# A change to a kernel

A Trainium2 kernel in raw Bass. Each change is traced through the code before it is run; then its result is given, and at the end why.

## The inputs

From the reference program:

~~~python
kernel_name = 'mk_gnn_ffn_d2_gnn_r8_99e1e2'
~~~

The reference program's inputs, by name, type and shape:

~~~text
x: float32 [1250, 512]
src: int32 [20000]
dst: int32 [20000]
L0_gnn_W: float32 [512, 1536]
L0_ffn_gate_w: float32 [512, 8]
L0_ffn_w1: float32 [8, 512, 256]
L0_ffn_w2: float32 [8, 256, 256]
L0_ffn_w3: float32 [8, 256, 512]
L0_ffn_n1: float32 [8, 256]
L0_ffn_n2: float32 [8, 256]
L1_gnn_W: float32 [512, 512]
L1_gnn_b: float32 [512]
L1_gnn_gamma: float32 [512]
L1_gnn_beta: float32 [512]
L1_ffn_w_gating: float32 [512, 6]
L1_ffn_gamma: float32 [512]
L1_ffn_w1: float32 [6, 512, 256]
L1_ffn_w2: float32 [6, 256, 512]
~~~

## The kernel

This version passes the check below. Parts that the changes do not touch are left out, as marked.

~~~python
from contextlib import ExitStack
import concourse.bass as bass
from concourse import mybir
F32 = mybir.dt.float32
BF16 = mybir.dt.bfloat16
I32 = mybir.dt.int32
U32 = mybir.dt.uint32
U16 = mybir.dt.uint16
ALU = mybir.AluOpType
ACT = mybir.ActivationFunctionType
X_AXIS = mybir.AxisListType.X
N, E = 1250, 20000
P, T = 125, 10
D, C = 512, 4
HEADS, DH = 8, 64
EP, ET = 125, 160
HALF = N // 2
# ... lines 18 to 21 left out
NEG = -1.0e30
# ... lines 23 to 25 left out
MT0 = (K0 * N + E0 * (TM - 1)) // TM
E1, H1 = 6, 256
MT1 = (N + E1 * (TM - 1)) // TM
LANES = 3
LN_EPS, RMS_EPS, GATE_EPS = 1e-5, 1e-6, 1e-9
assert E == EP * ET and N == P * T and MT0 % LANES == 0 and MT1 % LANES == 0
# ... lines 32 to 37 stand in the diff
def gnn_moe_kernel(nc, x, src, dst, L0_gnn_W, L0_ffn_gate_w, L0_ffn_w1, L0_ffn_w2, L0_ffn_w3,
                   L0_ffn_n1, L0_ffn_n2, L1_gnn_W, L1_gnn_b, L1_gnn_gamma, L1_gnn_beta,
                   L1_ffn_w_gating, L1_ffn_gamma, L1_ffn_w1, L1_ffn_w2, out):
    counts_d = nc.dram_tensor("counts_d", (N, N), F32).ap()
    logs_d = nc.dram_tensor("logs_d", (N, N), F32).ap()
    slots0_d = nc.dram_tensor("slots0_d", (MT0 * TM, D), F32).ap()
    slots1_d = nc.dram_tensor("slots1_d", (MT1 * TM, D), F32).ap()
    made0_d = nc.dram_tensor("made0_d", (MT0 * TM, D), F32).ap()
    made1_d = nc.dram_tensor("made1_d", (MT1 * TM, D), F32).ap()
    with ExitStack() as ctx:
        def sb(name, shape, dt=F32):
            return ctx.enter_context(nc.sbuf_tensor(name, shape, dt))
        def sem(name):
            return ctx.enter_context(nc.semaphore(name))
        X = sb("X", [P, T, D])
        XN = sb("XN", [P, T, D])
        XT = sb("XT", [128, C, N])
        R_W = sb("R_W", [128, 6144])
        R_B = sb("R_B", [128, 22500])
        R_A = sb("R_A", [128, 7680])
        Wqkv = R_W[:, :].rearrange("p (c n) -> p c n", c=C)
# ... lines 59 to 68 stand in the diff
        iota_dst = R_B[0:EP, 1820:1820 + 64].bitcast(U16)[:, 0:P]
        raw_idx = R_B[0:80, 2000:2500].bitcast(I32).rearrange("p (k e) -> p k e", k=2)
        idx_f = R_B[0:80, 2500:3250].rearrange("p (k e) -> p k e", k=3)
        src_f = R_B[0:80, 3250:3500]
        upper = R_B[0:80, 3500:3750]
        span_diag = R_B[0:80, 3750:4070].rearrange("p (k q) -> p k q", k=4)
        span_tmp = R_B[0:T, 4100:4100 + 5 * ET].rearrange("p (k t) -> p k t", k=5)
        packed = R_A[0:P, 0:HALF].bitcast(I32)
        unpacked = R_A[0:P, 650:650 + N].bitcast(I32)
        CT = R_A[0:P, 1900:1900 + N]
        lnCT = R_A[0:P, 3150:3150 + N]
        penalty = R_A[0:P, 4400:4400 + N]
        stage = R_A[0:P, 5650:5650 + N].rearrange("p (i n) -> p i n", i=T)
        idxT = R_B[0:EP, 6300:6300 + 3 * ET].rearrange("p (k t) -> p k t", k=3)
        win = R_B[0:EP, 6800:6800 + 3 * GEN_WIN].rearrange("p (k t) -> p k t", k=3)
        zero_rows = R_B[:, 7000:7512]
        ln_stage = R_B[0:P, 12500:12500 + N].rearrange("p (i n) -> p i n", i=T)
        sumCT = R_B[0:P, 5000:5000 + N]
        W1E = R_B[:, 0:8192].rearrange("p (e n) -> p e n", e=E0)
        W2E = R_B[:, 8192:12288].rearrange("p (e n) -> p e n", e=E0)
        W3E = R_B[:, 14308:22500].rearrange("p (e n) -> p e n", e=E0)
        N1B = R_W[:, 0:2048]
        N2B = R_W[:, 2048:4096]
        WG = R_W[:, 4096:6144].rearrange("p (c n) -> p c n", c=C)
        def lane(off, n):
            return [R_A[:, 2560 * k + off:2560 * k + off + n] for k in range(LANES)]
# ... lines 95 to 97 left out
        CS_B = XN[:, :, :].rearrange("p i d -> p (i d)")[:, 0:C * N].rearrange("p (i n) -> p i n", i=C)
        CS_C = R_B[0:P, 10000:10000 + (T - 2 * C) * N].rearrange("p (i n) -> p i n", i=T - 2 * C)
        counts_of = [part[:, i, :] for part, n in ((CS_A, C), (CS_B, C), (CS_C, T - 2 * C)) for i in range(n)]
        HS = [R_B[0:P, 12544 + D * i:12544 + D * i + D] for i in range(T)]
        BIAS, GAMMA, BETA = (R_B[:, 6144 + 512 * k:6656 + 512 * k] for k in range(3))
        AGG = [R_A[0:P, 512 * k:512 * k + 512] for k in range(2)]
        AGT = [R_A[:, 1024 + 512 * k:1536 + 512 * k].rearrange("p (c n) -> p c n", c=C) for k in range(2)]
        HG = [R_A[0:P, 2048 + 512 * k:2560 + 512 * k] for k in range(2)]
        XM = [R_W[0:P, D * i:D * i + D] for i in range(8)] + [R_A[0:P, 3072 + D * k:3072 + D * k + D] for k in range(2)]
        W1B = R_B[:, 0:6144].rearrange("p (e n) -> p e n", e=E1)
        GAM1 = R_B[:, 7680:8192]
# ... lines 109 to 118 stand in the diff
        ctl_f = sb("ctl_f", [1, 32])
        ctl = sb("ctl", [1, 32], I32)
        deg_in = sb("deg_in", [P, T])
        deg_part = sb("deg_part", [P, T])
        deg_out = sb("deg_out", [P, T])
        has_edge = sb("has_edge", [P, T])
# ... lines 125 to 133 stand in the diff
        half_pow = sb("half_pow", [128, T])
        before = sb("before", [128, 128])
        ones = sb("ones", [128, 128])
        gate_w = sb("gate_w", [128, C, 8])
        logits = R_A[0:P, 6900:6980].rearrange("p (a b) -> p a b", a=10)
        top = R_A[0:P, 6980:7060].rearrange("p (a b) -> p a b", a=10)
        top_i = R_A[0:P, 7060:7140].bitcast(U32).rearrange("p (a b) -> p a b", a=10)
        pick = R_A[0:P, 7140:7160].rearrange("p (a b) -> p a b", a=10)
        iota8 = sb("iota8", [P, 8])
        iotaT = sb("iotaT", [1, MT0])
        mask = R_A[0:P, 7160:7400].rearrange("p (a b c) -> p a b c", a=3, b=10)
        place = R_A[0:128, 7400:7480].rearrange("p (a b) -> p a b", a=10)
        cnt = sb("cnt", [128, 5, 8])
        cnt_i = sb("cnt_i", [128, 8], I32)
        owner = R_B[0:1, 12288:12288 + 8 * MT0].rearrange("p (t e) -> p t e", e=8)
# ... lines 149 to 153 left out
        sq = [R_B[:, 12544 + H0 * k:12544 + H0 * k + H0] for k in range(LANES)]
        ssum = sb("ssum", [128, LANES])
        rms = sb("rms", [128, LANES])
        ps = ctx.enter_context(nc.psum_tensor("ps", [128, 8 * 512], F32))
        def bank(b, rows=128, cols=512, off=0):
            return ps[0:rows, 512 * b + off:512 * b + off + cols]
        normed = [XN[:, i, :] for i in range(T)]
        names = """x_in edges_in w_in wg_in consts zero_made zeros_out
            idx_step idx_turned span_step diag_made span_sums ctl_sums ctl_ready
            win_made hot slots_free gen_win gen_hot gen_free gen_step
# ... lines 164 to 177 stand in the diff
            out_done pool_chain rows_added degi_made"""
        s = {n: sem(n) for n in names.split()}
        rows_in = [sem(f"rows_in{k}") for k in range(T)]
# ... lines 181 to 187 stand in the diff
        z_in = [s["z_in0"], s["z_in1"], s["z_in2"]]
        yy_out = [s["yy_out0"], s["yy_out1"], s["yy_out2"]]
        @block.sync
        def _(sp):
            sp.dma_start(raw_idx[:, 0, :], dst.rearrange("(q e) -> q e", q=80)).then_inc(S("edges_in"), 16)
            sp.dma_start(raw_idx[:, 1, :], src.rearrange("(q e) -> q e", q=80)).then_inc(S("edges_in"), 16)
            sp.dma_start(X[:, :, :], x.rearrange("(i p) d -> p i d", p=P)).then_inc(S("x_in"), 16)
# ... lines 195 to 197 left out
            for d, n in ((slots0_d, MT0), (slots1_d, MT1)):
                sp.dma_start(d.rearrange("(t p) d -> p t d", p=TM),
                             zero_rows.unsqueeze(1).to_broadcast([TM, n, D])).then_inc(S("zeros_out"), 16)
            def store_counts(b):
                sp.wait_ge(S("ct_moved"), 3 * b + 3)
                sp.dma_start(counts_d[:, bass.ds(b * P, P)].rearrange("(i p) d -> p i d", p=P),
                             stage).then_inc(S("counts_out"), 16)
                sp.wait_ge(S("lnct_moved"), 3 * b + 3)
                sp.dma_start(logs_d[:, bass.ds(b * P, P)].rearrange("(i p) d -> p i d", p=P),
# ... lines 207 to 230 stand in the diff
                             L0_ffn_w1[e].rearrange("(c p) n -> p c n", c=C)).then_inc(S("w1e_in"), 16)
            for n_, dest in ((L0_ffn_n1, N1B), (L0_ffn_n2, N2B)):
                sp.dma_start(dest, n_.rearrange("e h -> (e h)").partition_broadcast(128)).then_inc(S("nrm_in"), 16)
            for e in range(E0):
# ... lines 235 to 237 left out
            def mix_loads(slots, made, groups, ins, turned, outs, moved, meanwhile=None):
                def load(t, k, wait):
                    if wait is not None:
                        sp.wait_ge(turned, wait)
                    sp.dma_start(xs[k][:, :], slots[bass.ds(t * TM, TM), :]).then_inc(ins[k], 16)
                def store(t, k, g):
                    sp.wait_ge(moved, g * LANES + k + 1)
                    sp.dma_start(made[bass.ds(t * TM, TM), :], ys[k][:, :]).then_inc(outs[k], 16)
                for k in range(LANES):
                    load(k, k, None)
                with sp.Fori(0, groups - 1) as g:
# ... lines 249 to 257 left out
            sp.wait_ge(S("counts_out"), 16 * T)
            sp.dma_start(CS_A, counts_d[0:C * P, :].rearrange("(i p) d -> p i d", p=P)).then_inc(S("counts_in"), 16)
# ... lines 260 to 266 left out
            sp.dma_start(CS_C, counts_d[2 * C * P:N, :].rearrange("(i p) d -> p i d", p=P)).then_inc(S("counts_in"), 16)
# ... lines 268 to 283 left out
            for i in range(T):
                sp.wait_ge(S("x_stored"), i + 1)
                sp.dma_start(out[P * i:P * i + P, :], X[:, i, :]).then_inc(S("out_done"), 16)
# ... lines 287 to 289 left out
        def _(pe):
# ... lines 291 to 315 left out
            def count_window(g0, tiles, buf, *sems):
                count_group(g0, buf, *sems, first=True)
                with pe.Fori(1, tiles // GROUP - 1) as k:
                    count_group(g0 + k * GROUP, buf, *sems)
                count_group(g0 + (tiles - GROUP), buf, *sems, last=True)
# ... lines 321 to 380 left out
            for part in (1, 0):
                for j in range(4):
                    for q, (a, z) in enumerate(PIECES):
                        above_zero(pe, S("qk_moved"), n - 3)
                        for c in range(C):
                            w = part * D + j * 128
                            ins = pe.matmul(bank(2 + n % 4, 128, z - a), Wqkv[:, c, w:w + 128], XT[:, c, a:z],
                                            start=c == 0, stop=c == C - 1)
                        ins.then_inc(S("qk_made"), 1)
                        n += 1
            for i in range(T):
                above_zero(pe, S("v_moved"), i - 1)
                for c in range(C):
                    ins = pe.matmul(bank(i % 2, P), XT[:, c, i * P:i * P + P], Wqkv[:, c, 2 * D:3 * D],
                                    start=c == 0, stop=c == C - 1)
# ... lines 396 to 443 stand in the diff
                pe.matmul(bank(3, P, 8 * T), before[0:P, 0:P], m, start=True, stop=True)
                pe.matmul(bank(3, 128, 8 * T, 128), ones[0:P, :], m, start=True, stop=True,
                          skip_group_check=True).then_inc(made, 1)
# ... lines 447 to 453 left out
            def turn_lane(k, bk, source, n, turned, rows_=TM):
                for c in range(n):
                    ins = pe.transpose(bank(bk, 128, rows_, c * rows_), source[:, c * 128:c * 128 + 128],
                                       ident[0:rows_, 0:rows_])
                ins.then_inc(turned, 1)
            def expert_product(k, bk, lhs, weights, e, n, width, made):
                for c in range(n):
                    ins = pe.matmul(bank(bk, TM, width), lhs[:, c * TM:c * TM + TM],
                                    weights.rearrange("p e n -> p (e n)")[:, bass.ds(e * (n * width) + c * width, width)],
# ... lines 463 to 550 left out
        def _(act):
# ... lines 552 to 587 left out
            with act.Else():
                counts_and_logs(0)
                with act.Fori(1, T) as b:
# ... lines 591 to 594 left out
            def move_rows(n0):
                for i in range(T):
                    act.wait_ge(S("xt_turned"), n0 + i + 1)
                    act.activation(XT[:, :, i * P:i * P + P],
                                   bank(i % 2, 128, C * P).rearrange("p (c n) -> p c n", c=C), ACT.Copy)\
# ... lines 600 to 603 left out
            for part in (1, 0):
                for j in range(4):
                    for q, (a, z) in enumerate(PIECES):
                        act.wait_ge(S("qk_made"), n + 1)
# ... lines 608 to 651 stand in the diff
            def mix0(g):
                lanes_ = range(LANES)
                for k in lanes_:
                    act.wait_ge(S("xs_turned"), g * LANES + k + 1)
                    act.activation(xsT[k], bank(2 * k), ACT.Copy).then_inc(S("xs_moved"), 1)
# ... lines 657 to 659 left out
                for k in lanes_:
                    act.wait_ge(S("h1_turned"), g * LANES + k + 1)
                    act.activation(hT[k], bank(2 * k, 128, 256), ACT.Copy).then_inc(S("h1_moved"), 1)
# ... lines 663 to 665 left out
                for k in lanes_:
                    act.wait_ge(S("h2_turned"), g * LANES + k + 1)
                    act.activation(hT[k], bank(2 * k, 128, 256), ACT.Copy).then_inc(S("h2_moved"), 1)
            with act.Fori(0, MT0 // LANES) as g:
                mix0(g)
            for j in range(T):
# ... lines 672 to 676 left out
                if j:
                    act.wait_ge(S("hg_shift"), j)
                    act.activation(HG[1 - b], HG[1 - b], ACT.Gelu).then_inc(S("hg_gelu"), 1)
            act.wait_ge(S("hg_shift"), T)
            act.activation(HG[1], HG[1], ACT.Gelu).then_inc(S("hg_gelu"), 1)
            move_rows(2 * T)
            act.wait_ge(S("g1_step"), 3)
            act.activation(logits[:, :, 0:E1], logits[:, :, 0:E1], ACT.Exp).then_inc(S("g1_exp"), 1)
            def mix1(g):
                lanes_ = range(LANES)
                for k in lanes_:
                    act.wait_ge(S("z_turned"), g * LANES + k + 1)
                    act.activation(xsT[k], bank(2 * k), ACT.Copy).then_inc(S("z_moved"), 1)
# ... lines 690 to 692 left out
                for k in lanes_:
                    act.wait_ge(S("gg_turned"), g * LANES + k + 1)
                    act.activation(hT[k], bank(2 * k, 128, 256), ACT.Copy).then_inc(S("gg_moved"), 1)
# ... lines 696 to 698 left out
        def _(pool):
# ... lines 700 to 705 left out
            pool.memset(ident[:, :], 0.0)
# ... lines 707 to 722 left out
            pool.affine_select(out=ident[:, :], in_=ident[:, :], compare_op=ALU.not_equal, fill=1.0, base=0,
                               pattern=[[-1, 128]], channel_multiplier=1).then_inc(S("consts"), 1)
            def rstd_all(waited, n, eps, made):
                pool.wait_ge(waited, n)
# ... lines 727 to 747 stand in the diff
            pool.wait_ge(S("xn_made"), 2 * T)
            for k in range(K0):
                for i in range(T):
                    pool.indirect_dma_start(slots0_d, bass.IndirectOffsetOnAxis(ap=slot[:, k, i:i + 1], axis=0),
                                            XN[:, i, :], None).then_inc(S("rows_out"), 16)
            pool.wait_ge(S("deg_out_made"), T)
            link(pool.tensor_scalar(inv_in[:, :], deg_in[:, :], 1.0, None, ALU.max))
            link(pool.tensor_scalar(inv_out[:, :], deg_out[:, :], 1.0, None, ALU.max))
# ... lines 756 to 760 left out
            with pool.Fori(0, MT0 // LANES) as g:
# ... lines 762 to 768 left out
            def rstd_tile(waited, n, i, scale, made):
# ... lines 770 to 774 left out
                else:
                    link(pool.tensor_tensor(r, r, half_pow[0:P, 0:1], ALU.pow))
                    pool.tensor_tensor(r, r, scale, ALU.mult).then_inc(made, 1)
# ... lines 778 to 780 left out
                    rstd_tile(S("ln_stat"), 2 * T + n + 1, n, inv_out[:, n:n + 1], S("ln_rstd"))
# ... lines 782 to 786 left out
                rstd_tile(S("ln_stat"), 3 * T + 2 * j + 1, j, None, S("ln_rstd"))
                rstd_tile(S("ln_stat"), 3 * T + 2 * j + 2, j, None, S("ln_rstd"))
# ... lines 789 to 791 left out
                rstd_tile(S("hg_stat"), j + 1, j, None, S("hg_rstd"))
# ... lines 793 to 796 left out
            for i in range(T):
                pool.indirect_dma_start(slots1_d, bass.IndirectOffsetOnAxis(ap=slot[:, 0, i:i + 1], axis=0),
                                        XN[:, i, :], None).then_inc(S("rows1_out"), 16)
# ... lines 800 to 807 left out
        def _(dve):
# ... lines 809 to 835 left out
            least, greatest = bank(7, T, ET), bank(7, T, ET, ET)
# ... lines 837 to 854 left out
            def row_stats(source, i):
                link(dve.bn_stats(stats[0:P, i, :], source[:, i, :]))
                dve.bn_aggr(mv[0:P, i, :], stats[0:P, i, :]).then_inc(S("ln_stat"), 1)
# ... lines 858 to 860 left out
            def layer_norm_rows(n, source, scale=None):
                dve.wait_ge(S("ln_rstd"), n)
                for i in range(T):
                    if scale is None:
                        dve.tensor_scalar(XN[:, i, :], source[:, i, :], mv[0:P, i, 0:1], rstd[0:P, i:i + 1],
                                          ALU.subtract, ALU.mult).then_inc(S("xn_made"), 1)
# ... lines 867 to 881 left out
            def floor_one(b):
                dve.wait_ge(S("ct_made"), b + 1)
                dve.tensor_scalar(lnCT, CT, 1.0, None, ALU.max).then_inc(S("max_made"), 1)
                dve.tensor_scalar(penalty, CT, 0.5, NEG, ALU.is_lt, ALU.mult).then_inc(S("pen_made"), 1)
            def log_counts(b):
                dve.wait_ge(S("ln_made"), b + 1)
                dve.wait_ge(S("pen_made"), b + 1)
                dve.tensor_tensor(lnCT, lnCT, penalty, ALU.add).then_inc(S("lnct_made"), 1)
            def hot_group(g0, w0, hot, free):
                for k in range(GROUP):
                    dve.wait_ge(free, g0 + k + 1)
                    dve.tensor_scalar(oh_dst[:, k, :], iota_dst, win[:, 0, w0 + k:w0 + k + 1], None, ALU.is_equal)
                    dve.tensor_scalar(oh_src[:, k, :], iota_src, win[:, 1, w0 + k:w0 + k + 1],
                                      win[:, 2, w0 + k:w0 + k + 1], ALU.is_equal, ALU.mult).then_inc(hot, 1)
            def make_window(b, start, tiles, made, n):
                off = tile_off[0:EP, bass.ds(b, 1)] if not isinstance(b, int) else tile_off[0:EP, b:b + 1]
                dve.tensor_scalar(win[:, 0, 0:tiles], idxT[:, 0, bass.ds(start, tiles)], off, None, ALU.subtract)
                dve.tensor_copy(win[:, 1:3, 0:tiles], idxT[:, 1:3, bass.ds(start, tiles)]).then_inc(made, 1)
# ... lines 900 to 920 left out
            with dve.Else():
                NW = ET // GEN_WIN
                with dve.Fori(0, T) as b:
                    for w in range(NW):
# ... lines 925 to 934 left out
                        gstep(dve.tensor_copy(packed, ps[0:P, 0:HALF]), 1)
                        gstep(dve.tensor_scalar(unpacked[:, 0:HALF], packed, 2 ** SHIFT - 1, None, ALU.bitwise_and), 2)
                        gstep(dve.tensor_scalar(unpacked[:, HALF:N], packed, SHIFT, None, ALU.logical_shift_right), 3)
                        if w == 0:
                            dve.tensor_copy(sumCT, unpacked).then_inc(S("gen_fold"), 1)
                        else:
                            dve.tensor_tensor(sumCT, sumCT, unpacked, ALU.add).then_inc(S("gen_fold"), 1)
# ... lines 942 to 950 left out
            for i in range(T):
                dve.wait_ge(S("v_turned"), i + 1)
                if i == 0:
# ... lines 954 to 1015 stand in the diff
                    ins = dve.max(top[:, i, :], logits[:, i, :])
                link(ins)
                for i in range(T):
                    ins = dve.max_index(top_i[:, i, :], top[:, i, :], logits[:, i, :])
                link(ins)
            row_stats(X, T - 1)
            layer_norm_rows(2, X)
# ... lines 1023 to 1032 left out
            dve.tensor_tensor(mask[:, 2, :, :], mask[:, 0, :, :], mask[:, 1, :, :], ALU.add)\
# ... lines 1034 to 1068 left out
            def mix0(g):
# ... lines 1070 to 1080 left out
                for k in lanes_:
                    n = g * LANES + k + 1
                    dve.wait_ge(S("rms_made"), n)
                    dve.scalar_tensor_tensor(h1n[k], act1[k], rms[:, k:k + 1], N1B[:, bass.ds(e[k] * H0, H0)],
                                             ALU.mult, ALU.mult).then_inc(S("n1_made"), 1)
# ... lines 1086 to 1093 left out
                for k in lanes_:
                    n = g * LANES + k + 1
                    dve.wait_ge(S("rms2_made"), n)
                    dve.scalar_tensor_tensor(h2n[k], act1[k], rms[:, k:k + 1], N2B[:, bass.ds(e[k] * H0, H0)],
                                             ALU.mult, ALU.mult).then_inc(S("h2_scaled"), 1)
                    dve.wait_ge(S("h2_scaled"), n)
                    dve.tensor_tensor(h2n[k], h2n[k], h1n[k], ALU.add).then_inc(S("n2_made"), 1)
# ... lines 1101 to 1108 left out
            def add_rows(i, n, gate, nth):
                dve.scalar_tensor_tensor(X[:, i, :], rows[n], gate, X[:, i, :],
                                         ALU.mult, ALU.add).then_inc(S("rows_added"), 1)
                dve.wait_ge(S("rows_added"), nth)
            def rows_over_root(i):
                dve.wait_ge(S("ln_rstd"), 2 + i + 1)
                dve.tensor_scalar(HS[i], X[:, i, :], mv[0:P, i, 0:1], rstd[0:P, i:i + 1],
                                  ALU.subtract, ALU.mult).then_inc(S("hs_made"), 1)
# ... lines 1117 to 1126 left out
            def finish(j):
                b = j % 2
                dve.wait_ge(S("hg_made"), j + 1)
                dve.tensor_tensor(HG[b], bank(4 + b, P), BIAS[0:P, :], ALU.add).then_inc(S("hg_biased"), 1)
                dve.wait_ge(S("hg_biased"), j + 1)
                link(dve.bn_stats(stats[0:P, j, :], HG[b]))
                dve.bn_aggr(mv[0:P, j, :], stats[0:P, j, :]).then_inc(S("hg_stat"), 1)
                dve.wait_ge(S("hg_stat"), j + 1)
                dve.wait_ge(S("hg_rstd"), j + 1)
                link(dve.tensor_scalar(HG[b], HG[b], mv[0:P, j, 0:1], rstd[0:P, j:j + 1], ALU.subtract, ALU.mult))
                link(dve.tensor_tensor(HG[b], HG[b], GAMMA[0:P, :], ALU.mult))
                dve.tensor_tensor(HG[b], HG[b], BETA[0:P, :], ALU.add).then_inc(S("hg_shift"), 1)
            def add_layer(j):
                dve.wait_ge(S("hg_gelu"), j + 1)
# ... lines 1141 to 1143 left out
                dve.tensor_scalar(XM[j], X[:, j, :], mv[0:P, j, 0:1], rstd[0:P, j:j + 1],
                                  ALU.subtract, ALU.mult).then_inc(S("xn_made"), 1)
# ... lines 1146 to 1164 left out
            for i in range(T):
                link(dve.tensor_scalar(XN[:, i, :], XM[i], mv[0:P, i, 0:1], rstd[0:P, i:i + 1],
                                       ALU.subtract, ALU.mult))
                dve.tensor_tensor(XN[:, i, :], XN[:, i, :], GAM1[0:P, :], ALU.mult).then_inc(S("xn_made"), 1)
# ... lines 1169 to 1211 left out
def kernel(**inputs):
# ... lines 1213 to 1218 left out
    for name in _INS:
        a = _np.ascontiguousarray(inputs[name])
        arrays[f"in_{name}_dram"] = a
        args.append(nc.dram_tensor(f"in_{name}_dram", a.shape, _mybir.dt.from_np(a.dtype), kind="ExternalInput").ap())
    for i, (shape, dtype) in enumerate(_OUTS):
        dt = _mybir.dt.from_np(_np.dtype(dtype))
        args.append(nc.dram_tensor(f"out_{i}_dram", shape, dt, kind="ExternalOutput").ap())
# ... lines 1226 to 1228 left out
~~~

## The check

Each version is built for the chip and then run in the instruction-level simulator with its race detector on. The run must end, and the outputs must be finite and agree with the reference within bounds. A version can fail by a data race, a semaphore race, a deadlock, NaN or inf, wrong values, a read of memory that it has not written, or a refusal by the build. The simulator fills memory that was never written with NaN and refuses most reads of bytes that still belong to an earlier tile. The race detector takes semaphore waits and drains, with what follows from them, as order. Queue order serves between TensorE's matmuls and transposes, except in the row-tile case below; on another engine it does not order a compute instruction's write after an earlier compute instruction's read, whatever the distance. It also counts as data races, when nothing orders them, two engines on one PSUM bank and 32-partition quadrant, reads included; two matmuls from different row tiles of one tiling mode into one bank and quadrant; and two Pool instructions in which different Q7 cores both read or both write the same 16 partitions, the cores being counted from each operand's start partition. A wait on an engine's compute instruction covers its earlier compute instructions. Most reads of SBUF or PSUM bytes last written under another tensor's name are refused, padding included.

## Change 1, to the kernel above

~~~diff
--- before.py
+++ after.py
@@ -32,6 +32,21 @@
 assert WIN * EP < 2 ** SHIFT and GEN_WIN * EP < 2 ** SHIFT and ET % GEN_WIN == 0
 PIECES = ((0, 512), (512, 1024), (1024, N))
 TPIECES = ((0, 4), (4, 8), (8, 10))
+KPIECES = ((0, 417), (417, 834), (834, N))
+PAIRS = HEADS // 2
+UNITS = T * PAIRS
+BLOCKS = 5
+ACT_BLOCKS, DVE_BLOCKS = (0, 1, 3), (2, 4)
+def turned_ring():
+    order = []
+    for u in range(UNITS + 2):
+        if u >= 2:
+            order.append(("out", u - 2, 0))
+        if u < UNITS:
+            order += [("block", u, b) for b in range(BLOCKS)]
+    return order
+RING = turned_ring()
+RING_AT = {entry: n for n, entry in enumerate(RING)}
 def above_zero(eng, sem, value):
     if not (isinstance(value, int) and value <= 0):
         eng.wait_ge(sem, value)
@@ -59,10 +74,9 @@
         QT = R_B[:, 0:5000].rearrange("p (j n) -> p j n", j=4)
         KT = R_B[:, 5000:10000].rearrange("p (j n) -> p j n", j=4)
         LNB = [R_B[0:P, 10000 + 1250 * b:10000 + 1250 * b + N] for b in range(2)]
-        SC = [R_A[0:P, 1250 * b:1250 * b + N] for b in range(2)]
-        PR = [R_A[0:P, 2500 + 1250 * b:2500 + 1250 * b + N] for b in range(2)]
-        PT = [R_A[0:P, 5000 + 1250 * b:5000 + 1250 * b + N].rearrange("p (j n) -> p j n", j=T)
-              for b in range(2)]
+        SC = [[R_A[0:P, 1250 * (2 * b + h):1250 * (2 * b + h) + N] for h in range(2)] for b in range(2)]
+        PT = [R_W[0:P, 2 * N * b:2 * N * b + 2 * N].rearrange("p (j n) -> p j n", j=2 * T) for b in range(2)]
+        OT = [R_W[:, 4 * N + P * b:4 * N + P * b + P] for b in range(2)]
         oh_src = R_B[0:EP, 0:GROUP * HALF // 2].bitcast(BF16).rearrange("p (g n) -> p g n", g=GROUP)
         oh_dst = R_B[0:EP, 1250:1250 + GROUP * P // 2].bitcast(BF16).rearrange("p (g n) -> p g n", g=GROUP)
         iota_src = R_B[0:EP, 1500:1500 + 314].bitcast(U16)[:, 0:HALF]
@@ -109,10 +123,9 @@
         W2B = R_B[:, 12544:18688].rearrange("p (e n) -> p e n", e=E1)
         rows = [R_A[0:P, D * n:D * n + D] if n < 12 else R_B[0:P, D * (n - 12):D * (n - 12) + D]
                 for n in range(K0 * T)]
-        count_rows = [R_W[0:P, 640 + N * k:640 + N * k + N] for k in range(4)]
+        count_rows = [R_B[0:P, 14308 + N * k:14308 + N * k + N] for k in range(5)]
         ident = sb("ident", [128, 128])
         zeros_b = sb("zeros_b", [1, 640], BF16)
-        Qst = R_W[:, 0:4 * P].rearrange("p (j n) -> p j n", j=4)
         tile_off = sb("tile_off", [128, T])
         bounds = sb("bounds", [80, 4])
         spans = sb("spans", [T, 8])
@@ -125,9 +138,8 @@
         inv_in = sb("inv_in", [P, T])
         inv_out = sb("inv_out", [P, T])
         neg_max = sb("neg_max", [P, 4])
-        den = sb("den", [P, 2])
-        rden = sb("rden", [P, 2])
-        head_out = R_W[0:P, 512:640].rearrange("p (b n) -> p b n", b=2)
+        den = sb("den", [P, 4])
+        rden = sb("rden", [P, 4])
         stats = sb("stats", [128, T, 6])
         mv = sb("mv", [128, T, 2])
         rstd = sb("rstd", [128, T])
@@ -164,14 +176,14 @@
             packed_out unpacked_out ct_made max_made pen_made ln_made lnct_made
             ct_turned lnct_turned ct_moved lnct_moved counts_out
             dve_chain ln_stat ln_rstd xn_made xt_turned xt_moved v_turned v_moved
-            qk_made qk_moved q_staged s_made z_made p_made p_turned pt_moved_a pt_moved_v o_made o_moved
+            qk_made qk_moved s_made z_made p_made p_turned pt_moved_a pt_moved_v o_made ot_moved ot_turned
             rden_made x_added x_stored
             gate_in w1e_in w2e_in w3e_in nrm_in log_made mask_made rank_made gen_fold
             slot_made gate_step gate_exp rows_out xs_in0 xs_in1 xs_in2 xs_turned xs_moved h1_made g1_made
             ss_made rms_step rms_made n1_made h1_turned h1_moved h2_made g2_made ss2_made rms2_step
             rms2_made h2_scaled n2_made h2_turned h2_moved y_made y_moved y_out0 y_out1 y_out2
             counts_in logs_out vec_in hs_made agg_made agg_moved agg_turned agt_moved hg_made hg_biased
-            hg_stat hg_rstd hg_pow hg_shift hg_gelu
+            hg_stat hg_rstd hg_shift hg_gelu
             gate1_in w1b_in w2b_in gam_in log1_made g1_step g1_exp rank1_made deg_out_made
             log1_top slot1_made rows1_out z_in0 z_in1 z_in2 z_turned z_moved hh_made gg_made gg_turned
             gg_moved yy_made yy_moved yy_out0 yy_out1 yy_out2
@@ -181,7 +193,7 @@
         def S(n):
             return s[n]
         block = ctx.enter_context(nc.Block())
-        count_rows_in = [sem(f"count_rows_in{k}") for k in range(4)]
+        count_rows_in = [sem(f"count_rows_in{k}") for k in range(5)]
         logs_in = [sem("logs_in0"), sem("logs_in1")]
         xs_in = [s["xs_in0"], s["xs_in1"], s["xs_in2"]]
         y_out = [s["y_out0"], s["y_out1"], s["y_out2"]]
@@ -207,24 +219,26 @@
                              ln_stage).then_inc(S("logs_out"), 16)
             with sp.Fori(0, T) as b:
                 store_counts(b)
-            def load_logs(i, b, guard):
-                if guard:
-                    sp.wait_ge(S("z_made"), i * HEADS - HEADS)
-                sp.dma_start(LNB[b], logs_d[bass.ds(i * P, P), :]).then_inc(logs_in[b], 16)
+            def load_logs(i):
+                if i > 1:
+                    sp.wait_ge(S("z_made"), 6 * PAIRS * (i - 1))
+                sp.dma_start(LNB[i % 2], logs_d[i * P:i * P + P, :]).then_inc(logs_in[i % 2], 16)
             sp.wait_ge(S("logs_out"), 16 * T)
-            load_logs(0, 0, False)
-            load_logs(1, 1, False)
-            sp.wait_ge(S("qk_made"), 24)
-            sp.wait_ge(S("v_turned"), T)
+            load_logs(0)
+            load_logs(1)
+            sp.wait_ge(S("counts_out"), 16 * T)
             for i in range(T):
-                above_zero(sp, S("deg_out_made"), i - 3)
-                sp.dma_start(count_rows[i % 4], counts_d[i * P:i * P + P, :]).then_inc(count_rows_in[i % 4], 16)
+                if i > 4:
+                    sp.wait_ge(S("deg_out_made"), i - 4)
+                sp.dma_start(count_rows[i % 5], counts_d[i * P:i * P + P, :]).then_inc(count_rows_in[i % 5], 16)
+            load_logs(2)
+            load_logs(3)
+            sp.wait_ge(S("deg_out_made"), T)
             for e in range(E0):
                 sp.dma_start(W3E[:, e, :].rearrange("p (c n) -> p c n", c=2),
                              L0_ffn_w3[e].rearrange("(c p) n -> p c n", c=2)).then_inc(S("w3e_in"), 16)
-            with sp.Fori(1, T // 2) as ii:
-                load_logs(2 * ii, 0, True)
-                load_logs(2 * ii + 1, 1, True)
+            for i in range(4, T):
+                load_logs(i)
             sp.wait_ge(S("x_added"), T * HEADS)
             for e in range(E0):
                 sp.dma_start(W1E[:, e, :].rearrange("p (c n) -> p c n", c=C),
@@ -396,48 +410,62 @@
                 ins.then_inc(S("v_turned"), 1)
             pe.wait_ge(S("v_moved"), T)
             pe.wait_ge(S("qk_moved"), 24)
-            def scores(u, h, buf, j_staged, pieces=(0, 1, 2)):
-                r = DH * (h % 2)
-                if pieces[0] == 0:
-                    pe.wait_ge(S("q_staged"), j_staged)
-                    above_zero(pe, S("z_made"), u - 1)
-                for q in pieces:
-                    a, z = PIECES[q]
-                    ins = pe.matmul(bank(3 * buf + q, P, z - a), Qst[r:r + DH, h // 2, :],
-                                    KT[r:r + DH, h // 2, a:z], start=True, stop=True)
-                if pieces[-1] == 2:
-                    ins.then_inc(S("s_made"), 1)
-            def head(u, i, h, more, guard):
-                buf = h % 2
-                pe.wait_ge(S("p_made"), u + 1)
-                for q, (a, z) in enumerate(TPIECES):
-                    if q == 0 and guard:
-                        pe.wait_ge(S("pt_moved_a"), 2 * u)
-                    if q == 1 and guard:
-                        pe.wait_ge(S("o_moved"), u)
-                    if q == 2:
-                        pe.wait_ge(S("pt_moved_a"), 2 * u + 1)
-                    for jj in range(a, z):
-                        ins = pe.transpose(bank(6 + q % 2, P, P, (jj - a) * P), PR[buf][:, jj * P:jj * P + P],
+            def release_ring(n):
+                if n < 0:
+                    return
+                kind, u, b = RING[n]
+                if kind == "out":
+                    pe.wait_ge(S("x_added"), 2 * u + 2)
+                elif b in ACT_BLOCKS:
+                    pe.wait_ge(S("pt_moved_a"), 3 * u + ACT_BLOCKS.index(b) + 1)
+                else:
+                    pe.wait_ge(S("pt_moved_v"), 2 * u + DVE_BLOCKS.index(b) + 1)
+            def scores(u):
+                i, j = u // PAIRS, u % PAIRS
+                for t, (a, z) in enumerate(KPIECES):
+                    g = 3 * u + t
+                    for h in range(2):
+                        r = DH * h
+                        above_zero(pe, S("z_made"), 2 * (g - 2) + h + 1 if g > 1 else 0)
+                        pe.matmul(bank(2 * h + g % 2, P, z - a), QT[r:r + DH, j, i * P:i * P + P],
+                                  KT[r:r + DH, j, a:z], start=True, stop=True).then_inc(S("s_made"), 1)
+            def turn_weights(u):
+                for b in range(BLOCKS):
+                    n = RING_AT["block", u, b]
+                    pe.wait_ge(S("p_made"), 2 * u + 2)
+                    release_ring(n - 3)
+                    for k in range(4):
+                        kt, h = 2 * b + k // 2, k % 2
+                        ins = pe.transpose(bank(4 + n % 3, P, P, k * P), SC[u % 2][h][:, kt * P:kt * P + P],
                                            ident[0:P, 0:P])
                     ins.then_inc(S("p_turned"), 1)
-                    if more and q != 1:
-                        scores(u + 2, (h + 2) % HEADS, buf, i * 4 + (h + 2) // 2 + 1, (0,) if q == 0 else (1, 2))
-                pe.wait_ge(S("pt_moved_a"), 2 * u + 2)
-                pe.wait_ge(S("pt_moved_v"), u + 1)
-                for jj in range(T):
-                    ins = pe.matmul(bank(7, P, DH), PT[buf][:, jj, :],
-                                    XN[:, jj, h * DH:h * DH + DH], start=jj == 0, stop=jj == T - 1)
+            def weigh_values(u):
+                j = u % PAIRS
+                above_zero(pe, S("ot_moved"), u)
+                for kt in range(T):
+                    if kt % 2 == 0:
+                        release_ring(RING_AT["block", u, kt // 2])
+                    for h in range(2):
+                        r = DH * h
+                        ins = pe.matmul(ps[r:r + DH, 512 * 7:512 * 7 + P],
+                                        XN[:, kt, (2 * j + h) * DH:(2 * j + h) * DH + DH], PT[u % 2][:, 2 * kt + h, :],
+                                        start=kt == 0, stop=kt == T - 1)
                 ins.then_inc(S("o_made"), 1)
-            scores(0, 0, 0, 1)
-            scores(1, 1, 1, 1)
-            for h in range(HEADS):
-                head(h, 0, h, True, h > 0)
-            with pe.Fori(1, T - 1) as i:
-                for h in range(HEADS):
-                    head(i * HEADS + h, i, h, True, True)
-            for h in range(HEADS):
-                head((T - 1) * HEADS + h, T - 1, h, h < 6, True)
+            def turn_output(u):
+                n = RING_AT["out", u, 0]
+                pe.wait_ge(S("ot_moved"), u + 1)
+                release_ring(n - 3)
+                pe.transpose(bank(4 + n % 3, P, 128), OT[u % 2], ident[:, :]).then_inc(S("ot_turned"), 1)
+            scores(0)
+            for u in range(UNITS + 2):
+                if u + 1 < UNITS:
+                    scores(u + 1)
+                if u >= 2:
+                    turn_output(u - 2)
+                if u < UNITS:
+                    turn_weights(u)
+                if 1 <= u <= UNITS:
+                    weigh_values(u - 1)
             pe.wait_ge(S("x_added"), T * HEADS)
             def rank(mask_sem, mask_v, m, made):
                 pe.wait_ge(mask_sem, mask_v)
@@ -608,44 +636,32 @@
                         act.activation((KT if part else QT)[:, j, a:z], bank(2 + n % 4, 128, z - a), ACT.Copy,
                                        scale=1.0 if part else DH ** -0.5).then_inc(S("qk_moved"), 1)
                         n += 1
-            def exponential(u, h, guard):
-                buf = h % 2
-                act.wait_ge(S("z_made"), u + 1)
-                if guard:
-                    act.wait_ge(S("p_turned"), 3 * u - 3)
-                act.activation(PR[buf], SC[buf], ACT.Exp, bias=neg_max[:, h % 4:h % 4 + 1], scale=-1.0,
-                               accum_out=den[:, buf:buf + 1]).then_inc(S("p_made"), 1)
-            def move_turned(u, h):
-                buf = h % 2
-                for q in (0, 2):
-                    a, z = TPIECES[q]
-                    act.wait_ge(S("p_turned"), 3 * u + q + 1)
-                    if q == 0:
-                        above_zero(act, S("o_made"), u - 1)
-                    act.activation(PT[buf][:, a:z, :],
-                                   bank(6 + q % 2, P, (z - a) * P).rearrange("p (i n) -> p i n", n=P), ACT.Copy)\
-                       .then_inc(S("pt_moved_a"), 1)
-            def move_output(u, h):
+            def exponential(u, h):
+                act.wait_ge(S("z_made"), 6 * u + 5 + h)
+                act.activation(SC[u % 2][h], SC[u % 2][h], ACT.Exp, bias=neg_max[:, 2 * (u % 2) + h:2 * (u % 2) + h + 1],
+                               scale=-1.0, accum_out=den[:, 2 * (u % 2) + h:2 * (u % 2) + h + 1])\
+                   .then_inc(S("p_made"), 1)
+            def move_block(u, b):
+                act.wait_ge(S("p_turned"), BLOCKS * u + b + 1)
+                above_zero(act, S("o_made"), u - 1)
+                act.activation(PT[u % 2][:, 4 * b:4 * b + 4, :],
+                               bank(4 + RING_AT["block", u, b] % 3, P, 4 * P).rearrange("p (i n) -> p i n", n=P),
+                               ACT.Copy).then_inc(S("pt_moved_a"), 1)
+            def move_output(u):
                 act.wait_ge(S("o_made"), u + 1)
-                act.wait_ge(S("rden_made"), 2 * u + 2)
-                above_zero(act, S("x_added"), u - 1)
-                act.activation(head_out[:, h % 2, :], bank(7, P, DH), ACT.Copy, scale=rden[:, h % 2:h % 2 + 1])\
-                   .then_inc(S("o_moved"), 1)
-            exponential(0, 0, False)
-            for h in range(HEADS):
-                move_turned(h, h)
-                exponential(h + 1, h + 1, h >= 1)
-                move_output(h, h)
-            with act.Fori(1, T - 1) as i:
-                for h in range(HEADS):
-                    move_turned(i * HEADS + h, h)
-                    exponential(i * HEADS + h + 1, h + 1, True)
-                    move_output(i * HEADS + h, h)
-            for h in range(HEADS):
-                move_turned((T - 1) * HEADS + h, h)
-                if h < HEADS - 1:
-                    exponential((T - 1) * HEADS + h + 1, h + 1, True)
-                move_output((T - 1) * HEADS + h, h)
+                above_zero(act, S("ot_turned"), u - 1)
+                act.activation(OT[u % 2], bank(7, 128, P), ACT.Copy).then_inc(S("ot_moved"), 1)
+            exponential(0, 0)
+            exponential(0, 1)
+            for u in range(UNITS + 1):
+                if u < UNITS:
+                    for b in ACT_BLOCKS:
+                        move_block(u, b)
+                if u + 1 < UNITS:
+                    exponential(u + 1, 0)
+                    exponential(u + 1, 1)
+                if u >= 1:
+                    move_output(u - 1)
             move_rows(T)
             act.wait_ge(S("gate_step"), 1)
             act.activation(gates[:, 0, :], gates[:, 0, :], ACT.Exp).then_inc(S("gate_exp"), 1)
@@ -727,21 +743,6 @@
                 link(pool.tensor_scalar(rstd[0:P, :], mv[0:P, :, 1], 1.0, eps, ALU.mult, ALU.add))
                 pool.tensor_tensor(rstd[0:P, :], rstd[0:P, :], half_pow[0:P, :], ALU.pow).then_inc(made, 1)
             rstd_all(S("ln_stat"), T, LN_EPS, S("ln_rstd"))
-            pool.wait_ge(S("qk_moved"), 24)
-            for j in range(4):
-                pool.tensor_copy(Qst[:, j, :], QT[:, j, 0:P]).then_inc(S("q_staged"), 1)
-            def add_heads(i, stage_next):
-                for h in range(HEADS):
-                    if stage_next and h % 2 == 0:
-                        j = h // 2
-                        pool.wait_ge(S("s_made"), i * HEADS + h + 2)
-                        pool.tensor_copy(Qst[:, j, :], QT[:, j, bass.ds(i * P + P, P)]).then_inc(S("q_staged"), 1)
-                    xa = X[:, :, :].rearrange("p i d -> p (i d)")[:, bass.ds(i * D + h * DH, DH)]
-                    pool.wait_ge(S("o_moved"), i * HEADS + h + 1)
-                    pool.tensor_tensor(xa, xa, head_out[:, h % 2, :], ALU.add).then_inc(S("x_added"), 1)
-            with pool.Fori(0, T - 1) as i:
-                add_heads(i, True)
-            add_heads(T - 1, False)
             rstd_all(S("ln_stat"), 2 * T, LN_EPS, S("ln_rstd"))
             pool.wait_ge(S("slot_made"), 1)
             pool.wait_ge(S("zeros_out"), 32)
@@ -954,62 +955,74 @@
                     dve.wait_ge(S("xt_turned"), T)
                 dve.tensor_copy(XN[:, i, :], bank(i % 2, P)).then_inc(S("v_moved"), 1)
             dve.wait_ge(S("lnct_moved"), 3 * T)
-            def await_scores(u, tb, nth_logs, h):
-                if h == 0:
-                    dve.wait_ge(logs_in[tb], nth_logs)
-                dve.wait_ge(S("s_made"), u + 1)
-                above_zero(dve, S("p_made"), u - 1)
-            def negate_scores(tb, h):
-                buf = h % 2
-                dve.tensor_tensor_reduce(SC[buf], ps[0:P, 1536 * buf:1536 * buf + N], LNB[tb],
-                                         -1.0, 3.0e38, ALU.add, ALU.min, neg_max[:, h % 4:h % 4 + 1]).then_inc(S("z_made"), 1)
-            def move_turned(u, h):
-                buf = h % 2
-                a, z = TPIECES[1]
-                dve.wait_ge(S("p_turned"), 3 * u + 2)
+            def negate_scores(u, t):
+                i, j = u // PAIRS, u % PAIRS
+                a, z = KPIECES[t]
+                g = 3 * u + t
+                if t == 0:
+                    if j == 0:
+                        dve.wait_ge(logs_in[i % 2], 16 * (i // 2) + 16)
+                    above_zero(dve, S("p_turned"), BLOCKS * (u - 1))
+                for h in range(2):
+                    dve.wait_ge(S("s_made"), 2 * g + h + 1)
+                    least = neg_max[:, 2 * (u % 2) + h:2 * (u % 2) + h + 1]
+                    if t:
+                        dve.wait_ge(S("z_made"), 2 * (g - 1) + h + 1)
+                    dve.tensor_tensor_reduce(SC[u % 2][h][:, a:z], bank(2 * h + g % 2, P, z - a), LNB[i % 2][:, a:z],
+                                             -1.0, least if t else 3.0e38, ALU.add, ALU.min, least)\
+                       .then_inc(S("z_made"), 1)
+            def move_block(u, b):
+                dve.wait_ge(S("p_turned"), BLOCKS * u + b + 1)
                 above_zero(dve, S("o_made"), u - 1)
-                dve.tensor_copy(PT[buf][:, a:z, :], bank(7, P, (z - a) * P).rearrange("p (i n) -> p i n", n=P))\
+                dve.tensor_copy(PT[u % 2][:, 4 * b:4 * b + 4, :],
+                                bank(4 + RING_AT["block", u, b] % 3, P, 4 * P).rearrange("p (i n) -> p i n", n=P))\
                    .then_inc(S("pt_moved_v"), 1)
-            def inverse_den(u, i, h):
-                buf = h % 2
-                dve.wait_ge(S("p_made"), u + 1)
-                above_zero(dve, S("o_moved"), u - 1)
-                dve.reciprocal(rden[:, buf:buf + 1], den[:, buf:buf + 1]).then_inc(S("rden_made"), 1)
+            def inverse_den(u):
+                two = slice(2 * (u % 2), 2 * (u % 2) + 2)
+                dve.wait_ge(S("p_made"), 2 * u + 2)
+                above_zero(dve, S("x_added"), 2 * (u - 1))
+                dve.reciprocal(rden[:, two], den[:, two]).then_inc(S("rden_made"), 1)
                 dve.wait_ge(S("rden_made"), 2 * u + 1)
-                dve.scalar_tensor_tensor(rden[:, buf:buf + 1], neg_max[:, h % 4:h % 4 + 1], -0.1 * NEG,
-                                         rden[:, buf:buf + 1], ALU.is_lt, ALU.mult).then_inc(S("rden_made"), 1)
+                dve.scalar_tensor_tensor(rden[:, two], neg_max[:, two], -0.1 * NEG, rden[:, two],
+                                         ALU.is_lt, ALU.mult).then_inc(S("rden_made"), 1)
+            def add_output(u):
+                i, j = u // PAIRS, u % PAIRS
+                n = RING_AT["out", u, 0]
+                dve.wait_ge(S("ot_turned"), u + 1)
+                dve.wait_ge(S("rden_made"), 2 * u + 2)
+                for h in range(2):
+                    xa = X[:, i, (2 * j + h) * DH:(2 * j + h) * DH + DH]
+                    dve.scalar_tensor_tensor(xa, bank(4 + n % 3, P, DH, h * DH),
+                                             rden[:, 2 * (u % 2) + h:2 * (u % 2) + h + 1], xa,
+                                             ALU.mult, ALU.add).then_inc(S("x_added"), 1)
             def out_degree(i):
-                dve.wait_ge(count_rows_in[i % 4], 16 * (i // 4) + 16)
-                dve.tensor_reduce(deg_out[:, i:i + 1], count_rows[i % 4], X_AXIS, ALU.add)\
+                dve.wait_ge(count_rows_in[i % 5], 16 * (i // 5) + 16)
+                dve.tensor_reduce(deg_out[:, i:i + 1], count_rows[i % 5], X_AXIS, ALU.add)\
                    .then_inc(S("deg_out_made"), 1)
-            def attend(i, tb, nth_logs, last=False, norm=(), degrees=()):
-                for h in range(HEADS):
-                    u = i * HEADS + h
-                    more = not (last and h >= HEADS - 2)
-                    nxt = (tb, nth_logs, h + 2) if h < HEADS - 2 else (1 - tb, nth_logs + 16 * tb, h + 2 - HEADS)
-                    move_turned(u, h)
-                    if more:
-                        await_scores(u + 2, *nxt)
-                    inverse_den(u, i, h)
-                    if more:
-                        negate_scores(nxt[0], nxt[2])
-                    if h < len(degrees):
-                        out_degree(degrees[h])
-                    if h < len(norm):
-                        dve.wait_ge(S("x_added"), (norm[h] + 1) * HEADS)
-                        row_stats(X, norm[h])
             dve.wait_ge(S("counts_out"), 16 * T)
-            await_scores(0, 0, 16, 0)
-            negate_scores(0, 0)
-            await_scores(1, 0, 16, 1)
-            negate_scores(0, 1)
-            attend(0, 0, 16, degrees=range(5))
-            attend(1, 1, 16, degrees=range(5, T))
-            with dve.Fori(1, T // 2 - 1) as ii:
-                attend(2 * ii, 0, 16 * ii + 16)
-                attend(2 * ii + 1, 1, 16 * ii + 16)
-            attend(T - 2, 0, 8 * T, norm=range(T - 2))
-            attend(T - 1, 1, 8 * T, last=True, norm=(T - 2,))
+            for t in range(3):
+                negate_scores(0, t)
+            for u in range(UNITS + 2):
+                if u + 1 < UNITS:
+                    negate_scores(u + 1, 0)
+                if u >= 2:
+                    add_output(u - 2)
+                if u < UNITS:
+                    inverse_den(u)
+                if u + 1 < UNITS:
+                    negate_scores(u + 1, 1)
+                if u < UNITS:
+                    move_block(u, DVE_BLOCKS[0])
+                if u + 1 < UNITS:
+                    negate_scores(u + 1, 2)
+                if u < UNITS:
+                    move_block(u, DVE_BLOCKS[1])
+                if u < T:
+                    out_degree(u)
+                elif u % PAIRS == 2 and u >= T + PAIRS:
+                    for i in (range(u // PAIRS) if u == T + PAIRS else (u // PAIRS - 1,)):
+                        dve.wait_ge(S("x_added"), (i + 1) * HEADS)
+                        row_stats(X, i)
             dve.wait_ge(S("x_added"), T * HEADS)
             def two_best():
                 for i in range(T):
~~~

### Trace

1. The diff, hunk by hunk.
 - Constants: KPIECES (417, 417, 416), PAIRS=4, UNITS=40, BLOCKS=5, RING (turn blocks and output turns over PSUM banks 4-6).
 - Views: SC becomes four rows in R_A 0:5000; PT in R_W 0:5000, OT in R_W 5000:5250; PR, Qst and head_out go.
 - count_rows: five rows at R_B 14308:20558.
 - den and rden widen to 4 columns.
 - Semaphores: q_staged, o_moved, hg_pow go; ot_moved, ot_turned come; count_rows_in has five.
 - sync: load_logs unrolled, count-row loads moved ahead, W3E after deg_out_made.
 - pe: scores, turn_weights, weigh_values, turn_output.
 - act: exponential in place, move_block, move_output.
 - pool: Q staging and head additions removed.
 - dve: negate_scores by thirds, move_block, inverse_den, add_output, out_degree, row_stats.

2. Space. R_W is 6144 wide, OT ends at 5250. R_A is 7680 wide, SC ends at 5000. count_rows end at 14308+6250=20558, below 22500. QT 0:5000, KT 5000:10000 and LNB 10000:12500 of R_B are disjoint from count_rows. den and rden grow by 8 bytes each. Nothing collides inside the attention phase.

3. Does PT overwrite Wqkv while V or QK matmuls still read it? The first PT write waits `p_turned` >= 1, from pe after `pe.wait_ge(S("v_moved"), T)` and `qk_moved` 24. The V matmuls precede those waits through v_turned, so the order follows. SC writes over R_A: CT, lnCT and stage belonged to counting; dve waits `lnct_moved` 3*T and `counts_out` 16*T. Is the DMA from `stage` (5650 up) touched? SC stops at 5000. penalty and lnCT were read by dve itself, by act or by pe turning, which precede lnct_moved. The ln_stage reads in R_B 12500:13750 are not under count_rows. LNB1 at 11250:12500 is clear too.

4. Do count_rows hit live bytes? R_B 14308:20558 in the printed views belongs to W3E, HS, W2B, sq. The load waits `counts_out` 16*T. W3E loads wait `deg_out_made` T, after every count-row read. sync issues rows 5-9 on `deg_out_made` i-4: row 5 reuses slot 0 and needs 1 read, correct. The semaphore count is 16*(i//5)+16: 16 for rows 0-4, 32 after. Row 5 is loaded only after the wait consumed row 0. Closed.

5. Logs. load_logs(2) and (3) wait z_made 6*4*(i-1): 24 and 48; z_made per unit is 6, per tile 24. load 2 reuses slot 0 after tile 0's 24 increments, correct; load 9 needs 192, tile 7 done. dve waits logs_in 16*(i//2)+16. Can sync deadlock? It waits deg_out_made 1..5 before load_logs(2); dve does out_degree at u=0..9. Load 2 is needed by negate_scores(8,0) in iteration u=7. Row 9 needs deg_out_made 5, finished at u=4. load_logs(3) waits z_made 48, met in u=7 (unit 7's end is z_made 48, reached in iteration 6). Then sync waits deg_out_made 10, at u=9. Tile 2 began after load 2. load_logs(3) is issued before that wait. load 4 needs 72. Tile 4 starts at unit 16. No cycle.

6. Ring. RING: u=0 blocks n=0-4; u=1 n=5-9; u=2 out0 n=10, blocks 11-15. The pe order at u=2: turn_output(0), turn_weights(2): same order. `release_ring(n - 3)` before writing bank 4+n%3. n=3 releases block 0: pt_moved_a 1. n=5 releases entry 2 (block b=2, dve index 0): pt_moved_v 1. n=13 releases out 0: x_added 2. All correct.

7. Do scores touch banks 0-3 only? bank(2*h+g%2): h=0 banks 0,1; h=1 banks 2,3. Wait z_made 2*(g-2)+h+1: z_made increments in order t, h, so the read of piece g-2, head h, is number 2(g-2)+h+1. Correct. Earlier use of banks 0-5 by QK and V is closed by v_moved and qk_moved. Bank 6 and 7 earlier: bank 7 held spans, and later counting use is in lines not printed, before lnct_moved; p_made follows dve's lnct_moved wait.
 The two heads sit on row tiles r=0 and r=64, K=64, in different banks. The Trainium skill forbids different row tiles in one bank and quadrant at once. Bank 0 is always row tile 0 and bank 2 row tile 64. Later transposes use banks 4-6 with 125 rows. Closed.

8. weigh_values: output partitions r..r+64 of bank 7, columns 0:125, K=125, lhsT XN [125,64], moving PT [125,125]. Out start partition 0 or 64: column tiles, M=64, legal. The two groups interleave in one bank but in different quadrants (0-1 against 2-3); `first_mm` clears only quadrants written, so they are independent on the Trainium skill's PSUM page. Both are column tiles in one row tile, so queue order serves. The `start` at kt==0 for h=1 does not disturb h=0. Does the group check mind? Rank uses `skip_group_check=True` for two groups on the same partitions of one bank; here partitions differ, and the printed lines do not show that the check ignores partitions.

9. PT indices: block b holds slots 4b..4b+3 with k -> kt=2b+k//2, h=k%2, slot 2kt+h=4b+k. weigh_values reads 2*kt+h: matched. Its ring release at even kt awaits block kt//2's move. PT free: move_block waits o_made u-1, so unit u-2 finished. Both engines. Good.

10. exponential: in place on SC, wait z_made 6u+5+h: t=2,h is increment 6u+4+h+1. Correct, and all earlier z_made are on dve, completed in order. accum_out den slot 2*(u%2)+h: previous reader, inverse_den(u-2), precedes negate_scores(u,·) on dve; is its completion awaited? act's wait on z_made of a later dve instruction covers earlier ones. Reading neg_max: fine. The scratch output SC in place within one activation is elementwise.
 neg_max overwrite by negate_scores(u+1,0), slot of u-1: read by exponential(u-1) (act) and by inverse_den(u-1) on dve. dve waits p_turned 5*u, after p_made 2u, so act is ordered. inverse_den(u-1)'s last read precedes on dve; ordering needs a wait that covers it, such as one for rden_made 2u. add_output(u-2) waits only rden_made 2u-2. In iteration u, the order is negate_scores(u+1,0), add_output(u-2); inverse_den(u-1) ran in iteration u-1, followed by negate_scores(u,1), with `dve.wait_ge(S("z_made"), 2*(g-1)+h+1)`: waits for t=0's z_made, before inverse_den. But negate_scores(u,2) waits for z_made of (u,1), issued after inverse_den(u-1); "a wait on an engine's compute instruction covers its earlier compute instructions". Closed.

11. X: add_output writes xa in place; x read by earlier row_stats; per slice only once. rden slot reuse waits x_added 2(u-1): unit u-2 complete, closing inverse_den's write. In iteration u add_output(u-2) precedes it. OK. SC reuse: negate_scores(u+1,0) waits p_turned 5u, unit u-1's turns done, right.

12. Deadlock walk. pe at u=0: scores(0), scores(1), turn_weights(0) waits p_made 2. scores(1) t=0 (g=3) waits z_made 3,4 by dve; t=2 (g=5) waits z_made 7,8, i.e. piece g=3, negate_scores(1,0) in dve iteration 0, needing only s_made. g=4 needs z_made 5,6. dve inverse_den(0) needs p_made 2, act supplies. negate(1,1), move_block(0,2) needs p_turned 3: block 2 n=2 free. negate(1,2), move_block(0,4) needs block 4: n=4 releases n=1 by act. Fine.
 u=2: pe scores(3) g=11 waits z_made for g=9, negate_scores(3,0), dve iteration 2's first, needing p_turned 10: unit 1's turns, done. dve add_output(0) waits ot_turned 1; pe turn_output(0) waits ot_moved 1: act's move_output(0) at act iteration 1, after exponential(2) needing z_made 18 from dve iteration 1. act's move needs o_made 1: pe weigh_values(0) at pe iteration 1, after turn_weights(1), whose last block n=9 releases n=6 (act). weigh_values(0) needs pt_moved of unit 0. No cycle. turn_output then n=10 releases n=7 (u=1,b=2, dve): done in dve iteration 1. Block n=14 (u=2,b=3) releases n=11. Good. Tail: u=40, 41 turn_output 38, 39; weigh_values(39) at u=40; move_output(39) at act u=40. Complete.

13. OT: [128,125]; bank(7,128,125) read after o_made u+1; next weigh_values waits ot_moved u. OT reuse waits ot_turned u-1, i.e. unit u-2. Transpose with the 128x128 ident gives [125,128]; head h in columns h*64. Bank 7 pe write against act read is closed by those waits.

14. row_stats: u=14: i in 0..2 with x_added 24 at most, 2 per unit gives 12 units; add_output through unit 12 done, 26. u=18: i=3, x_added 32; units through 16 give 34. u=38: i=8, 72; units to 36 give 74. i=9 follows by the remaining `row_stats(X, T - 1)`. Pool's rstd_all waits ln_stat 2T: the ten arrive. stats/mv rewriting: mv was read by layer_norm in the first layer on dve; pool's read of mv closed by ln_rstd. `link` uses dve_chain, unprinted body; its calls here are unrolled.
 Removed Pool work: its `wait_ge(qk_moved)` guarded only staging. The second rstd_all overwrites rstd after ln_stat 2T, which dve issues after its normalisation reads; covered.

15. Downstream: R_W loads of N1B, N2B, WG. Line 235-237 and N1B issue after sync's x_added wait 80, past all PT and OT use. add_output's last pair follows OT transposes. W1E/W2E over QT/KT likewise; WG's load is not printed there. W3E at 14308 only follows degrees. logits in R_A 6900 do not touch SC. Banks 0-3 for later move_rows, route and rank: pe waits x_added 80.

16. Legality: tensor_tensor_reduce now takes `least` as both initial scalar and accumulator at one address, with dve waiting the previous z_made first; scalar operand as [P,1] in place of a constant. Min over negated values: z = -(s+ln), min chains over thirds. One PSUM input each. Scale -1.0 applies to z, and neg_max is the min of z; exp(-z+min z) is right. neg_max < -0.1*NEG test matches.

17. Forecast: ring release and the in-place SC reuse are the riskiest; `above_zero(dve, S("p_turned"), BLOCKS * (u - 1))` closes the latter and `release_ring(n - 3)` the former. No printed line leaves a fault open; the likely outcome is a pass, the residual risk being an unprinted neighbour or a race on a moved load.

Verdict before the run: it passes the check (chance of passing: 77 in 100).

### Result

The version passed the check. It also gave the right result on a Trainium2 chip.

## Why change 1 passed

A near version failed with a data race:

~~~text
RaceCondition: Single-core race (core 0)
WRITE(mv) without proper synchronization with prior op READ(mv) which is Pool instruction #22, but this WRITE is only synchronized with Pool instructions through #21.
Prior Instruction I-6993 :  PL TensorScalarPtr wait:S[ln_stat]>=20 out=[dt.float32@rstd_set:[[10, 125], [1, 10]]] in=[dt.float32@mv_set+1:[[20, 125], [2, 10]], 1, 0.00001] op0=AluOpType.mult reverse0=False op1=AluOpType.add reverse1=False apply_transpose=False is_tensor_scalar_addr=False is_scalar_tensor_tensor=False is_tensor_tensor_scan=False negate_second_output=False  update:S[pool_chain]++1
[cut]
~~~

From that version to this one:

~~~diff
--- before.py
+++ after.py
@@ -1020,5 +1020,5 @@
                 if u < T:
                     out_degree(u)
-                elif u % PAIRS == 2:
+                elif u % PAIRS == 2 and u >= T + PAIRS:
                     for i in (range(u // PAIRS) if u == T + PAIRS else (u // PAIRS - 1,)):
                         dve.wait_ge(S("x_added"), (i + 1) * HEADS)
~~~

The near version broke the count behind `ln_stat`. Pool's second `rstd_all(S("ln_stat"), 2 * T, LN_EPS, S("ln_rstd"))` reads column 1 of all ten rows of `mv` once `ln_stat` reaches 20. So exactly ten `row_stats` calls must take it from 10 to 20, with row 9's the last.

The line `elif u % PAIRS == 2 and u >= T + PAIRS:` keeps that count. It fires at u = 14 (rows 0 to 2) and then at 18, 22, 26, 30, 34 and 38 (rows 3 to 8). With `row_stats(X, T - 1)` the total is ten, and the twentieth increment is row 9's own.

The near version lacks `u >= T + PAIRS`. There u = 10 also passes, since 10 % 4 is 2, and the tuple branch yields `10 // 4 - 1`, row 1. Row 1 is counted again at u = 14. `ln_stat` then reaches 20 with row 8, at u = 38, and Pool may read `mv` before row 9's statistics exist.

The message names that read: Pool's TensorScalarPtr with `wait:S[ln_stat]>=20`, over `mv_set`. The unordered write is row 9's `bn_aggr`, by elimination: it is the next write of `mv` after that twentieth increment and waits for nothing of Pool's, while `layer_norm_rows(2, X)`, which comes next, waits for `ln_rstd`. The rule, from the check and the message, is that a write needs an ordering after an earlier read by another engine. That Pool could also take a stale row 9 follows from the code; not run on a chip.

The trace in hindsight. Step 14 decided it: it took rows 0 to 2 at u = 14, row 3 at u = 18, row 8 at u = 38 and row 9 last, and concluded "the ten arrive". It did not set out why u = 10 is excluded, nor that an extra call would release Pool early, and step 17 ranked other places as riskiest.

Step 5 is false in "met in u=7": `z_made` 48 is the last increment of unit 7, issued by dve in iteration 6, as its own parenthesis says; the conclusion stands. Step 4 is false in listing `sq` under 14308:20558: the `L0_ffn_w3` load takes two pieces of 128 rows, so `H0` is 256 and `sq` ends at 12544 + 3 * 256 = 13312; nothing rests on it.

The result settles step 8's doubt about the group check on the two interleaved bank 7 groups: this version passed the check. Step 7 on earlier bank 7 use, step 14 on `link` and step 15 on WG's load rested on left-out lines.

To carry over. When per-row work moves into an unrolled loop under a modulo condition, list every index that satisfies it, the first ones included, and check that the semaphore's total makes the consumer's threshold coincide with the last row.
